# A change to a kernel

A Trainium2 kernel in raw Bass. Each change is traced through the code before it is run; then its result is given, and at the end why.

## The inputs

From the reference program:

~~~python
kernel_name = 'mk_macaron_d4_jaxref_r8_d0d5e8'
~~~

The reference program's inputs, by name, type and shape:

~~~text
L0_attn_src: float32 [16, 256, 128]
L0_attn_Wq: float32 [128, 128]
L0_attn_bq: float32 [128]
L0_attn_Wk: float32 [128, 128]
L0_attn_bk: float32 [128]
L0_attn_Wv: float32 [128, 128]
L0_attn_bv: float32 [128]
L0_attn_Wo: float32 [128, 128]
L0_attn_bo: float32 [128]
L0_ffn_wg: float32 [64, 128]
L0_ffn_shared_w1: float32 [768, 128]
L0_ffn_shared_w2: float32 [128, 384]
L0_ffn_expert_w1: float32 [64, 768, 128]
L0_ffn_expert_w2: float32 [64, 128, 384]
L1_attn_in_W: float32 [128, 128]
L1_attn_in_b: float32 [128]
L1_attn_log_dt: float32 [128]
L1_attn_C: float32 [128, 32, 2]
L1_attn_log_A_real: float32 [128, 32]
L1_attn_A_imag: float32 [128, 32]
L1_attn_D_skip: float32 [128]
L1_attn_glu_W: float32 [256, 128]
L1_attn_glu_b: float32 [256]
L1_attn_out_W: float32 [128, 128]
L1_attn_out_b: float32 [128]
L1_ffn_U1: float32 [128, 32]
L1_ffn_V1: float32 [32, 512]
L1_ffn_b1: float32 [512]
L1_ffn_U2: float32 [512, 32]
L1_ffn_V2: float32 [32, 128]
L1_ffn_b2: float32 [128]
L2_attn_Wq: float32 [128, 128]
L2_attn_Wk: float32 [128, 128]
L2_attn_Wv: float32 [128, 128]
L2_attn_Wo: float32 [128, 128]
L2_attn_global_token_indices: int32 [16]
L2_ffn_W1: float32 [512, 128]
L2_ffn_b1: float32 [512]
L2_ffn_W2: float32 [128, 512]
L2_ffn_b2: float32 [128]
L3_attn_ln_w: float32 [128]
L3_attn_ln_b: float32 [128]
L3_attn_in_proj_w: float32 [512, 128]
L3_attn_conv_w: float32 [256, 1, 4]
L3_attn_conv_b: float32 [256]
L3_attn_x_proj_w: float32 [40, 256]
L3_attn_dt_proj_w: float32 [256, 8]
L3_attn_dt_proj_b: float32 [256]
L3_attn_A_log: float32 [256, 16]
L3_attn_D: float32 [256]
L3_attn_out_proj_w: float32 [128, 256]
L3_ffn_qw: float32 [128, 128]
L3_ffn_qb: float32 [128]
L3_ffn_kw: float32 [128, 32]
L3_ffn_kb: float32 [32]
L3_ffn_vw: float32 [128, 32]
L3_ffn_vb: float32 [32]
L3_ffn_ow: float32 [128, 128]
L3_ffn_ob: float32 [128]
L3_ffn_gate_w: float32 [128, 8]
L3_ffn_w1: float32 [8, 128, 256]
L3_ffn_w2: float32 [8, 256, 128]
L3_ffn_norm1_w: float32 [128]
L3_ffn_norm2_w: float32 [128]
~~~

## The kernel

This version passes the check below. Parts that the changes do not touch are left out, as marked.

~~~python
from contextlib import ExitStack
import concourse.bass as bass
from concourse import mybir
F32 = mybir.dt.float32
BF16 = mybir.dt.bfloat16
U32 = mybir.dt.uint32
I32 = mybir.dt.int32
ALU = mybir.AluOpType
ACT = mybir.ActivationFunctionType
AX_X = mybir.AxisListType.X
P = 128
D = 128
TOKENS = 4096
SEQ = 256
TILES = TOKENS // P
TPG = 4
GROUPS = TILES // TPG
# ... lines 18 to 43 left out
    def sem(self, name):
        self.sems.append(self.nc.alloc_semaphore(f"{self.name}_{name}"))
        return self.sems[-1]
# ... lines 47 to 51 left out
def ahead(eng, n, unroll, front, body):
# ... lines 53 to 61 left out
    if n // unroll > 2:
        with eng.Fori(1, n // unroll - 1) as i:
            steps(i, False)
    steps(n // unroll - 1, True)
def stream(eng, n, unroll, step):
# ... lines 67 to 74 left out
    if n // unroll > 2:
        with eng.Fori(1, n // unroll - 1) as i:
            steps(i, False)
    steps(n // unroll - 1, True)
def each(eng, n, unroll, body):
    for u in range(unroll):
        body(0, u, u)
    with eng.Fori(1, n // unroll) as i:
# ... lines 83 to 89 left out
def hold(eng, mark, sem, value):
    eng.wait_ge(sem, value)
    eng.sem_inc(mark, 1)
# ... lines 93 to 95 left out
    def __init__(self, ph, c, name, n, y=None):
# ... lines 97 to 137 left out
class Carried:
    def __init__(self, sb):
        self.mv, self.y = sb("carried_mv", [P, TILES, 2]), sb("carried_y", [P, TILES])
# ... lines 141 to 172 left out
class Norms:
    def __init__(self, ph, c, first_tiles):
# ... lines 175 to 178 left out
        self.mv = c.carried.mv if roots else ph.sb("mv", [P, TILES, 2])
        self.y = c.carried.y if roots else ph.sb("ln_y", [P, TILES])
        self.todo = [t for t in range(self.head) if not roots], [t for t in range(self.head, TILES) if t not in done]
        self.rsqrt = [None if roots else Rsqrt(ph, c, "ln0", self.head, y=self.y[:, 0:self.head]),
                      Rsqrt(ph, c, "ln1", TILES - self.head, y=self.y[:, self.head:TILES])]
        self.st = ph.sb("st", [P, TILES, 6])
# ... lines 185 to 187 left out
    def dve(self, v, part):
# ... lines 189 to 199 left out
        a, b = ((0, self.head), (self.head, TILES))[part]
# ... lines 201 to 204 left out
    def wait(self, eng, last):
        part = self.part(last)
        if self.rsqrt[part] is not None:
            eng.wait_ge(self.rsqrt[part].solved, 1)
def weave(eng, n, unroll, group):
# ... lines 210 to 215 left out
    if n // unroll > 2:
        with eng.Fori(1, n // unroll - 1) as i:
            steps(i, False)
    steps(n // unroll - 1, True)
class Front:
    def __init__(self, ph, c, x, perm=None, norm=True, late=False):
# ... lines 222 to 229 left out
        self.turned = ph.sem("turned")
        self.xnT_ready = ph.sem("xnT_ready")
    def dve(self, v, k, p):
# ... lines 233 to 235 left out
        if k >= 2:
            hold(v, self.c.mark_v, self.turned, k - 1)
        self.nc.vector.tensor_copy(self.xn[p][:, :, 0:D], tiles4(self.x, k)).then_inc(self.rows_ready, TPG)
    def dve_rows(self, v, k, p):
        nc, mv, y = self.nc, self.norms.mv, self.norms.y
        if k >= 2:
            v.wait_ge(self.turned, k - 1)
# ... lines 243 to 256 left out
    def pe(self, pe, k, p):
# ... lines 258 to 262 left out
        m.then_inc(self.turned, 1)
    def act(self, a, k, p):
        a.wait_ge(self.turned, k + 1)
# ... lines 266 to 268 left out
def load_x(sp, c, w, n):
    a, b = ((0, TPG), (TPG, TILES))[n]
    sp.dma_start(c.x[:, a:b, :], w["x"].rearrange("(t p) d -> p t d", p=P)[:, a:b, :]).then_inc(c.x_in[n], 16)
def setup(nc, c, w, in_parts):
    with Phase(nc, "setup") as ph:
        made, out = ph.sem("made"), ph.sem("converted")
        below = ph.sb("below", [P, P])
        ti = ph.sb("ti", [P, TILES], I32)
# ... lines 277 to 294 left out
        def _(g):
# ... lines 296 to 306 left out
            nc.gpsimd.iota(ti[:, :], pattern=[[P, TILES]], base=0, channel_multiplier=1).then_inc(made, 1)
# ... lines 308 to 381 left out
HEAD = TILES // 2
# ... lines 383 to 391 left out
def lowrank_ffn(nc, c, name, w, cv=None):
    with Phase(nc, name) as ph:
# ... lines 394 to 414 left out
        def _(sp):
# ... lines 416 to 422 left out
            if cv:
                for s in range(cv.RING):
                    cv.load(sp, s)
# ... lines 426 to 648 left out
class RoutingApart:
    E, K, CAP = 8, 2, 1280
    DEPTH, LATE = 4, 4
    PER = 16 * TPG * K
    def __init__(self, ph, c, m, source, bank):
# ... lines 654 to 656 left out
        self.row = [ph.sb(f"row{i}", [P, TPG, m.R]) for i in range(self.DEPTH)]
        self.idx = [ph.sb(f"idx{i}", [P, TPG * K], U32) for i in range(self.DEPTH)]
        self.xT = [ph.sb(f"xT{i}", [P, GT]) for i in range(2)]
        self.read = [ph.sb(f"read{i}", [P, 2, TPG, E]) for i in range(2)]
# ... lines 661 to 666 left out
        self.before = [ph.sb(f"before{i}", [P, TPG, E], BF16) for i in range(2)]
# ... lines 668 to 673 left out
        self.paced_until = TILES // 2
# ... lines 675 to 684 left out
    def pool_start(self, g):
        g.sem_inc(self.rows_free, self.DEPTH)
        self.last_slot = g.to_reg(SLOTS - 1)
    def pool_row(self, g, n):
        g.wait_ge(self.scaled, TPG * (n + 1))
        if n >= self.DEPTH:
            g.wait_ge(self.sent[n % 2], self.PER * ((n - self.DEPTH) // 2 + 1))
        self.nc.gpsimd.tensor_copy(self.row[n % self.DEPTH][:, :, 0:D], tiles4(self.source, n)).then_inc(self.row_ready, 1)
# ... lines 693 to 697 left out
    def pool_tile(self, g, n, t):
        u = n % self.DEPTH
# ... lines 700 to 736 left out
    def dve_copy(self, v, b):
# ... lines 738 to 744 left out
        self.nc.vector.tensor_copy(self.read[k % 2][:, lo:hi, :, :].rearrange("p x t e -> p (x t e)"),
                                   self.bank[:, lo * n:hi * n]).then_inc(self.copied, 1)
    def dve_slots(self, v, b, n):
# ... lines 748 to 751 left out
        r3 = self.read[k % 2][:, 1, :, :]
# ... lines 753 to 760 left out
        V.tensor_copy(self.idx[n % self.DEPTH][:, :], self.slotf[:, :]).then_inc(self.idx_ready, 1)
# ... lines 762 to 790 left out
    def dve_weights(self, v, n):
        V, u, E = self.nc.vector, n % self.DEPTH, self.E
# ... lines 793 to 816 left out
    def act_exp(self, a, b):
        n = self.group(b, 5)
        if n is not None:
# ... lines 820 to 823 left out
            self.nc.scalar.activation(self.gates[:, :, :], self.read[k % 2][:, 0, :, :], ACT.Exp, scale=-1.0
# ... lines 825 to 862 left out
class FullAttention:
    NB, SUBS, LEAD, NX = 16, 8, 14, 7
    DK = 8
    def __init__(self, ph, c, wq, wk, wv, wo, bq=None, bk=None, bv=None, bo=None, addend=None, kept=None):
        def ring(name, n, shape, dt=F32):
            return [ph.sb(f"{name}{i}", shape, dt) for i in range(n)]
        self.nc, self.c, self.ph = ph.nc, c, ph
# ... lines 870 to 874 left out
        self.shift = ph.sb("shift", [P, TILES])
# ... lines 876 to 884 left out
        self.on, self.oT = ph.sb("on", [P, T]), ph.sb("oT", [P, T])
# ... lines 886 to 890 left out
        (self.made, self.shift_ready, self.rows, self.xb_ready, self.turned, self.xnT_ready, self.qk_done,
         self.qkT_ready, self.qk_in, self.v_done, self.v_ready) = (
            ph.sem(s) for s in ("made", "shift_ready", "rows", "xb_ready", "turned", "xnT_ready", "qk_done",
# ... lines 894 to 923 left out
    def strips(self, eng, n, made):
        eng.memset(self.qk[n][:, :, 0, :], 0.0).then_inc(made, 1)
        eng.memset(self.qk[n][:, :, 1, :], 1.0).then_inc(made, 1)
# ... lines 927 to 998 left out
    def dve_shift(self, v, part):
        a, b = ((0, self.norms.head), (self.norms.head, TILES))[part]
# ... lines 1001 to 1004 left out
    def dve_rows(self, v, n):
        self.norms.wait(v, 2 * n + 1)
        if n >= 2:
            v.wait_ge(self.turned, n - 1)
# ... lines 1009 to 1097 left out
    def act_normal(self, a, n):
        a.wait_ge(self.shift_ready, self.norms.part(2 * n + 1) + 1)
        if n >= 2:
            a.wait_ge(self.turned, n - 1)
# ... lines 1102 to 1105 left out
    def act_rows(self, a, n):
        a.wait_ge(self.turned, n + 1)
# ... lines 1108 to 1179 left out
    def pe_rows(self, pe, n):
# ... lines 1181 to 1187 left out
        m.then_inc(self.turned, 1)
# ... lines 1189 to 1360 left out
    def __init__(self, ph, w, kz, keep=None):
# ... lines 1362 to 1516 left out
class Routing:
    E, K, CAP, F = 64, 8, 160, 3
    DEPTH = 8
# ... lines 1520 to 1524 left out
    def __init__(self, ph, c, m, front, logits, hidden, out, kept=GROUPS):
# ... lines 1526 to 1530 left out
        self.row = [ph.sb(f"row{i}", [P, TPG, m.R]) for i in range(self.DEPTH)]
        self.idx = [ph.sb(f"idx{i}", [P, TPG, self.K], U32) for i in range(self.DEPTH)]
        self.full = [ph.sb(f"full{i}", [P, 1], I32) for i in range(self.DEPTH)]
# ... lines 1534 to 1543 left out
        self.before = [ph.sb(f"before{i}", [P, TPG, E], BF16) for i in range(2)]
# ... lines 1545 to 1547 left out
        self.st, self.mv = ph.sb("rst", [P, 2, 6]), ph.sb("rmv", [P, TILES, 2])
# ... lines 1549 to 1573 left out
    def pool_scatter(self, g, n, t, j, sent):
        u = n % self.DEPTH
# ... lines 1576 to 1578 left out
    def pool_send(self, g, n):
# ... lines 1580 to 1592 left out
        before = 0 if n < self.KNOWN else self.PER * (n - self.KNOWN)
        g.wait_ge(self.full_ready, n - self.SURE + 1)
        least = g.value_load(self.full[n % self.DEPTH][0:1, 0:1], min_val=0, max_val=TOKENS)
# ... lines 1596 to 1620 left out
    def dve_rows(self, v, n):
        a, u = TPG * n, n % self.DEPTH
# ... lines 1623 to 1657 left out
    def dve_weights(self, v, n):
        V, u, E = self.nc.vector, n % self.DEPTH, self.E
# ... lines 1660 to 1664 left out
    def dve_slots(self, v, n):
        V, u, E = self.nc.vector, n % self.DEPTH, self.E
# ... lines 1667 to 1693 left out
    def dve_full(self, v, n):
        k = n - self.SURE
        if 0 <= k < len(self.FIRST):
            v.wait_ge(self.line_in, 16 * (k + 1))
            self.step(v, self.nc.vector.tensor_reduce(self.most[:, :], self.line[k][:, :], AX_X, ALU.max))
            self.nc.vector.tensor_scalar(self.full[n % self.DEPTH][0:1, :], self.most[:, :], 0.0, float(self.CAP),
# ... lines 1700 to 1731 left out
    def pe_front(self, pe, n):
# ... lines 1733 to 1735 left out
        for t in range(TPG):
            ins = self.nc.tensor.transpose(self.front[:, t * P:(t + 1) * P], self.row[n % self.DEPTH][:, t, 0:D],
# ... lines 1738 to 1781 left out
class BlockAttention:
    NB, DK, B = 16, 16, 64
    QK_IN, MX_IN, RING = 80, 16, 5
    def __init__(self, ph, c, wq, wk, wv, wo, bq, bk, bv, bo):
# ... lines 1786 to 1799 left out
        self.on, self.oT = ph.sb("on", [P, T]), ph.sb("oT", [P, T])
# ... lines 1801 to 1803 left out
        (self.made, self.rows, self.xb_ready, self.turned, self.xnT_ready, self.qk_done,
         self.qkT_ready, self.v_done, self.v_ready) = (
            ph.sem(s) for s in ("made", "rows", "xb_ready", "turned", "xnT_ready", "qk_done",
# ... lines 1807 to 1876 left out
    def dve_rows(self, v, n):
        self.norms.wait(v, 2 * n + 1)
        if n >= 2:
            v.wait_ge(self.turned, n - 1)
# ... lines 1881 to 1962 left out
    def act_rows(self, a, n):
        a.wait_ge(self.turned, n + 1)
# ... lines 1965 to 2028 left out
    def pe_rows(self, pe, n):
# ... lines 2030 to 2034 left out
        m.then_inc(self.turned, 1)
# ... lines 2036 to 2302 left out
class Mixture:
    def __init__(self, nc, ctx, name, E):
        self.apart = E == 8
        self.E, self.R = E, D + (2 * E if self.apart else E + 1)
        self.rows = nc.dram_tensor(f"{name}_rows", (SLOTS, self.R), F32, kind="Internal").ap()
        if self.apart:
            self.all_tables = nc.dram_tensor(f"{name}_tables", (TABLES * TABLE, D), F32, kind="Internal").ap()
            self.tables = [self.all_tables[i * TABLE:(i + 1) * TABLE, :] for i in range(TABLES)]
        else:
            self.tables = [nc.dram_tensor(f"{name}_table{i}", (TABLE, D), F32, kind="Internal").ap()
# ... lines 2313 to 2325 left out
def clear(c, sp, name):
# ... lines 2327 to 2331 left out
    for t in m.tables:
        sp.dma_start(t[0:TOKENS, :].rearrange("(p n i) d -> p n (i d)", p=P, i=8),
                     c.nil[:, :].unsqueeze(1).to_broadcast([P, TILES // 8, 8 * D])).then_inc(m.tables_cleared, 16)
        sp.dma_start(t[TOKENS:, :].rearrange("(p i) d -> p (i d)", i=4),
                     c.nil[0:SUB, 0:4 * D]).then_inc(m.tables_cleared, 16)
def routing_alone(nc, c, name, w, m, mats, kernel, parts):
    with Phase(nc, name) as ph:
# ... lines 2339 to 2341 left out
        c.kz_of[kernel] = nc.dram_tensor(f"{kernel}_kernel", (D, W_KZ), F32, kind="Internal").ap()
# ... lines 2343 to 2423 left out
class Matrices:
    def __init__(self, ph, w1, w2, C1, KC, places):
        self.w1, self.w2, self.places = w1, w2, places
        self.t1 = [ph.sb(f"w1_{i}", [P, C1 * P]) for i in range(places)]
        self.t2 = [ph.sb(f"w2_{i}", [P, KC, D]) for i in range(places)]
        self.loaded = [ph.sem(f"loaded{i}") for i in range(places)]
# ... lines 2430 to 2434 left out
    def load_first(self, sp):
        for e in range(self.places):
            self.load(sp, e, e)
    LOADED = 32
def experts(nc, c, name, w, m, mats, E, C1, KC, A, gated, sub=SUB, U=4, unroll=None, kernel=None):
    rows, tables, apart = m.rows, m.tables, m.apart
    with Phase(nc, name) as ph:
# ... lines 2442 to 2445 left out
        stay = mats.places == E
        RING = 5 if U % 4 else 4
        assert U % RING == 0 and (unroll if stay else PER == 1 and mats.places == U)
# ... lines 2449 to 2459 left out
        turned, xe_ready, h_done, s_ready, g_ready, o_done, y_ready, idx_ready = (
            ph.sem(s) for s in ("turned", "xe_ready", "h_done", "s_ready", "g_ready", "o_done", "y_ready", "idx_ready"))
# ... lines 2462 to 2470 left out
        def _(sp):
            def load(i, u):
                n, p = U * i + u, u % U
                if not isinstance(n, int) or n >= U:
                    sp.wait_ge(y_ready, n - U + 1)
# ... lines 2476 to 2487 left out
        def _(pe):
# ... lines 2489 to 2493 left out
            def turn(i, u, n):
# ... lines 2495 to 2499 left out
                mm.then_inc(turned, 1)
# ... lines 2501 to 2509 left out
            def output(i, u, n):
                p = u % 2
                pe.wait_ge(g_ready, n + 1)
                if not isinstance(n, int) or n >= 2:
                    pe.wait_ge(y_ready, n - 1)
# ... lines 2515 to 2531 left out
        def _(a_):
            def copy(i, u, n):
                a_.wait_ge(turned, n + 1)
# ... lines 2535 to 2552 left out
        def _(v):
            def step(at):
# ... lines 2555 to 2568 left out
                nc.vector.tensor_tensor(y[u % RING][:, :, :], ob[p][0:sub, 0:A * D].rearrange("p (a d) -> p a d", a=A),
                                        row[u % U][:, :, bass.ds(D + expert(i, u), 1)].to_broadcast([sub, A, D]),
                                        ALU.mult).then_inc(y_ready, 1)
# ... lines 2572 to 2581 left out
        def _(g):
            last_row = g.to_reg((TABLES if apart else 1) * TABLE - 1)
            g.wait_ge(m.tables_cleared, m.TABLES_CLEARED)
            def step(at):
# ... lines 2586 to 2588 left out
                hold(g, c.mark_g, y_ready, n + 1)
# ... lines 2590 to 2604 left out
def combine(nc, c, name, tables):
    with Phase(nc, name) as ph:
        DEPTH = 4
        acc = [ph.sb(f"acc{i}", [P, TABLES, GT]) for i in range(DEPTH)]
        s01 = [ph.sb(f"s01{i}", [P, GT]) for i in range(2)]
        loaded = [ph.sem(f"loaded{i}") for i in range(DEPTH)]
# ... lines 2611 to 2614 left out
        def _(sp):
            def load(i, u):
                k = DEPTH * i + u
                if not isinstance(k, int) or k >= DEPTH:
                    sp.wait_ge(free, k - DEPTH + 1)
# ... lines 2620 to 2623 left out
            for u in range(DEPTH):
                load(0, u)
            with sp.Fori(1, GROUPS // DEPTH) as i:
                for u in range(DEPTH):
# ... lines 2628 to 2632 left out
        def _(v):
# ... lines 2634 to 2657 left out
            stream(v, GROUPS, DEPTH, step)
# ... lines 2659 to 2750 left out
def gqa_moe(nc, c, name, w, out=None):
    m = c.mixtures[name]
    with ExitStack() as ctx:
        src = ctx.enter_context(nc.sbuf_tensor(name + "_src", [P, TILES, D], F32))
# ... lines 2755 to 2759 left out
def grouped_attention(nc, c, name, w, src, m, mats):
    with Phase(nc, name) as ph:
# ... lines 2762 to 2768 left out
        LATE = at.NB - 2
# ... lines 2770 to 2853 left out
class Convolution:
# ... lines 2855 to 2860 left out
    def inputs(self, ph):
        self.u = ph.sb("u", [P, D, 48])
        self.yT = ph.sb("yT", [P, TILES, P])
# ... lines 2864 to 2867 left out
def lowrank_and_s4d(nc, c, ffn, name, w):
# ... lines 2869 to 2871 left out
    with Phase(nc, name) as outer:
        cv = Convolution(outer, c.kz_of[name])
        lowrank_ffn(nc, c, ffn, w, cv)
        with Phase(nc, name + "u") as inner:
            cv.inputs(inner)
            s4d_input(nc, c, name + "i", w, cv)
            s4d_mix(nc, c, name + "t", w, cv)
def state_kernel_alone(nc, c, ph, name, w):
    c.kz_of[name] = nc.dram_tensor(f"{name}_kernel", (D, W_KZ), F32, kind="Internal").ap()
# ... lines 2881 to 2894 left out
        sk.act_angles(a)
    @block.vector
    def _(v):
        for _ in sk.steps(v):
            pass
        for _ in sk.products(v):
            pass
def s4d_input(nc, c, name, w, cv):
    with Phase(nc, name) as ph:
        win, bin_, bo = ph.sb("win", [P, D]), ph.sb("bin", [P, D]), ph.sb("bo", [P, D])
        fr = Front(ph, c, c.x, perm=c.mirror)
        ub = [ph.bank(f"u{i}") for i in range(2)]
        weights, u_done, u_ready, x_ready, blank = (
            ph.sem(s) for s in ("weights", "u_done", "u_ready", "x_ready", "blank"))
        block = ph.block()
        @block.sync
        def _(sp):
            sp.dma_start(win[:, :], w["L1_attn_in_W"]).then_inc(weights, 16)
            for dst, src in ((bin_, "in_b"), (bo, "out_b")):
                sp.dma_start(dst[:, :], w["L1_attn_" + src][0, :].partition_broadcast(P)).then_inc(weights, 16)
        @block.gpsimd
        def _(g):
            fr.pool_start(g)
            nc.gpsimd.memset(cv.u[:, :, 0:16], 0.0).then_inc(blank, 1)
            g.wait_ge(weights, 48)
            for k in range(GROUPS):
                g.wait_ge(fr.rows_ready, TPG * (k + 1))
                xt = tiles4(c.x, k)
                nc.gpsimd.tensor_tensor(xt, xt, bo[:, :].unsqueeze(1).to_broadcast([P, TPG, D]), ALU.add
                                        ).then_inc(blank, 1)
        @block.vector
        def _(v):
            def residual(k):
                v.wait_ge(blank, k + 2)
                xt = tiles4(c.x, k)
                nc.vector.tensor_tensor(xt, xt, fr.xn[k % 2][:, :, :], ALU.add).then_inc(x_ready, 1)
            def inputs(k):
                v.wait_ge(u_done, k + 1)
                nc.vector.tensor_tensor(
                    cv.u[:, :, 16:48].rearrange("p d (q m) -> p m q d", q=2)[:, 2 * k:2 * k + 2, :, :],
                    ub[k % 2][:, :].rearrange("p (m q d) -> p m q d", m=2, q=2),
                    bin_[:, :].unsqueeze(1).unsqueeze(1).to_broadcast([P, 2, 2, D]), ALU.add).then_inc(u_ready, 1)
            fr.dve_start(v)
            for k in range(-2, GROUPS):
                if k + 2 < GROUPS:
                    if k + 2 >= 2:
                        v.wait_ge(x_ready, k + 1)
                    fr.dve_rows(v, k + 2, k % 2)
                if 0 <= k + 1 < GROUPS:
                    residual(k + 1)
                if k == 0:
                    v.wait_ge(weights, 48)
                if k >= 0:
                    inputs(k)
        @block.scalar
        def _(a):
            for k in range(GROUPS):
                fr.act(a, k, k % 2)
        @block.tensor
        def _(pe):
            def products(k):
                if k == 0:
                    pe.wait_ge(weights, 48)
                pe.wait_ge(fr.xnT_ready, k + 1)
                if k >= 2:
                    pe.wait_ge(u_ready, k - 1)
                for t in range(TPG):
                    m = nc.tensor.matmul(ub[k % 2][:, t * D:(t + 1) * D], fr.xnT[k % 2][:, t * P:(t + 1) * P], win[:, :],
                                         start=True, stop=True)
                m.then_inc(u_done, 1)
            for k in range(-1, GROUPS):
                if k + 1 < GROUPS:
                    fr.pe(pe, k + 1, (k + 1) % 2)
                if k >= 0:
                    products(k)
def s4d_mix(nc, c, name, w, cv):
    with Phase(nc, name) as ph:
        wg, wo, bg = ph.sb("wg", [P, 2 * D]), ph.sb("wo", [P, D]), ph.sb("bg", [P, 2])
        yb = [ph.bank(f"y{i}") for i in range(2)]
        DEPTH = 4
# ... lines 2975 to 2981 stand in the diff
        if mask:
            mask.within(ph)
        places = [range(8 * (k % 4) + k // 4, 8 * (k % 4) + k // 4 + 7, 2) for k in range(GROUPS)]
# ... lines 2985 to 2994 stand in the diff
                sp.dma_start(dst[:], w["L1_attn_" + src]).then_inc(weights, 16)
            if mask:
# ... lines 2997 to 3006 stand in the diff
                mask.pool()
            nx.pool(g)
        @block.vector
        def _(v):
            if mask:
                mask.dve(v)
            v.wait_ge(weights, 48)
            def gate(k):
                v.wait_ge(sg_ready, k + 1)
                nc.vector.scalar_tensor_tensor(out=vT[k % 2][:, :], in0=zb[k % 2][0][:, :], scalar=bg[:, 0:1],
                                               in1=sg[k % 2][:, :], op0=ALU.add, op1=ALU.mult).then_inc(v_ready, 1)
            def add(k):
                v.wait_ge(o_done, k + 1)
                xt = c.x[:, places[k].start:places[k].stop:2, :]
                nc.vector.tensor_tensor(xt, xt, ob[k % 2][:, :].rearrange("p (t d) -> p t d", t=TPG), ALU.add
                                        ).then_inc(o_free, 1)
            for k in range(-1, GROUPS):
                if k + 1 < GROUPS:
                    gate(k + 1)
                if k >= 0:
                    add(k)
                if k >= 1:
                    v.wait_ge(o_free, k)
                    nx.dve(v, k - 1)
                if k == 6:
                    nx.dve_root(v, 5)
            nx.dve_last(v)
        @block.scalar
        def _(a):
# ... lines 3036 to 3046 stand in the diff
                nc.scalar.activation(sg[k % 2][:, :], zb[k % 2][1][:, :], ACT.Sigmoid, bias=bg[:, 1:2]
                                     ).then_inc(sg_ready, 1)
        @block.tensor
        def _(pe):
            def convolve(n):
                if n >= 2:
                    pe.wait_ge(y_ready, n - 1)
                for g in range(4):
                    if g % 2 == 0:
                        pe.wait_ge(cv.loaded[2 * n + g // 2], 16)
                    for part in range(2):
                        for j in range(4):
                            ch = 16 * n + 4 * g + j
                            top = cv.top[ch // cv.CH % cv.RING][:, ch % cv.CH, :]
                            m = nc.tensor.matmul(yb[n % 2][32 * j:32 * j + 32, g * P:(g + 1) * P],
                                                 cv.u[:, ch, 16 - 16 * part:48 - 16 * part],
                                                 top[:, part * P:(part + 1) * P], start=(part == 0), stop=(part == 1),
                                                 tile_position=(0, 32 * j), skip_group_check=True)
                m.then_inc(y_done, 1)
            def halves(k):
                if k >= 2:
                    pe.wait_ge(v_ready, k - 1)
                for j in range(2):
                    m = nc.tensor.matmul(zb[k % 2][j][:, :], wg[:, j * D:(j + 1) * D],
                                         cv.yT[:, 4 * k:4 * k + 4, :].rearrange("p t n -> p (t n)"), start=True, stop=True)
                m.then_inc(z_done, 1)
            def output(k):
                pe.wait_ge(v_ready, k + 1)
                if k >= 2:
                    pe.wait_ge(o_free, k - 1)
                for t in range(TPG):
                    m = nc.tensor.matmul(ob[k % 2][:, t * D:(t + 1) * D], vT[k % 2][:, t * P:(t + 1) * P], wo[:, :],
                                         start=True, stop=True)
                m.then_inc(o_done, 1)
# ... lines 3081 to 3088 stand in the diff
                    halves(k + 1)
                output(k)
def mamba(nc, c, name, w):
    c.carried.take()
    with Phase(nc, name + "m") as ph:
        CC, N, RK = 2, 16, 8
        STEPS = GROUPS * N
        SPG = GT // SEQ
        QUARTER = N // 4
        EDGE = 1e30
        edges = (slice(SEQ, SEQ + 1), slice(0, GT, SEQ))
        def rows_of(n, shape=None, dt=F32):
            return [ph.sb(f"{n}{i}", shape or [P, GT], dt) for i in range(2)]
        win, xpw, dtw, wo = ph.sb("win", [P, 512]), ph.sb("xpw", [P, CC, P]), ph.sb("dtw", [RK, 256]), ph.sb(
            "wo", [P, CC, D])
        lnw, lnb, cw, cb = ph.sb("lnw", [P, 1]), ph.sb("lnb", [P, 1]), ph.sb("cw", [P, CC, 4]), ph.sb("cb", [P, CC])
        dtb, al, dd = ph.sb("dtb", [P, CC]), ph.sb("al", [P, CC, N]), ph.sb("dd", [P, CC])
        sel, taps = ph.sb("sel", [P, N, P], BF16), ph.sb("taps", [P, CC, 4, P])
        st, mv = ph.sb("st", [P, TILES, 6]), ph.sb("mv", [P, TILES, 2])
        spans = ((0, TPG), (TPG, TILES))
        var = [ph.sb(f"var{i}", [P, 2, b - a]) for i, (a, b) in enumerate(spans)]
        rs = [Rsqrt(ph, c, f"ln{i}", 2 * (b - a)) for i, (a, b) in enumerate(spans)]
        gain, shift, shift2 = (ph.sb(n, [P, TILES]) for n in ("gain", "shift", "shift2"))
        xn, xnT = rows_of("xn", [P, TPG, D]), rows_of("xnT")
        xpad = rows_of("xpad", [P, SPG, SEQ + 3])
        ra, ve, yT = rows_of("ra"), rows_of("ve"), rows_of("yT")
        zs, xs, dl = ([rows_of(f"{n}{j}") for j in range(CC)] for n in ("zs", "xs", "dl"))
        DB, HH = 4, 3
        du = rows_of("du", [P, CC, GT])
        db, hh, hc = ([ph.sb(f"{n}{i}", [P, CC * GT]) for i in range(r)] for n, r in (("db", DB), ("hh", HH), ("hc", 2)))
        bs = [ph.sb(f"bs{q}", [P, QUARTER, GT]) for q in range(4)]
        dbc, rest, parts = ph.sb("dbc", [P, GT]), ph.sb("rest", [P, GT]), rows_of("parts", None, BF16)
        b_rows = [nc.dram_tensor(f"{name}_b{i}", (N, GT), F32, kind="Internal").ap() for i in range(2)]
        mb, cbk = ph.bank("misc"), ph.bank("c")
        dA = [ph.pair(f"dA{i}") for i in range(2)]
        yb = [ph.bank(f"y{i}") for i in range(CC)]
        halves = [slice(j * GT, (j + 1) * GT) for j in range(CC)]
        first_xz, first_conv, first_dt = (mb[:, :], dA[1][:, halves[1]], yb[0][:, :], yb[1][:, :]), (
            mb[:, :], dA[1][:, halves[0]]), (mb[:, :], cbk[:, :])
        weights, taps_in, made, padded, turned_taps, rates, negated, relued, first_db, z_read = (
            ph.sem(s) for s in ("weights", "taps_in", "made", "padded", "turned_taps", "rates", "negated", "relued", "first_db",
                                "z_read"))
        WEIGHTS = 160
        stats, moments, variances, scaled, rows_ready, turned, xnT_ready, x_ready = (
            ph.sem(s) for s in ("stats", "moments", "variances", "scaled", "rows_ready", "turned", "xnT_ready", "x_ready"))
        xz_done, xz_read, conv_done, conv_read, silu_z, xs_ready, dbc_done, dbc_ready, dt_done, dt_read = (
            ph.sem(s) for s in ("xz_done", "xz_read", "conv_done", "conv_read", "silu_z", "xs_ready", "dbc_done",
                                "dbc_ready", "dt_done", "dt_read"))
        exped, soft, split, rest_ready, parts_ready, stored, dl_ready, du_ready, edge = (
            ph.sem(s) for s in ("exped", "soft", "split", "rest_ready", "parts_ready", "stored", "dl_ready", "du_ready",
                                "edge"))
        loaded = [ph.sem(f"loaded{q}") for q in range(4)]
        db_ready, dA_ready, h_ready, c_done, hc_ready, summed, yy, y_ready, o_done, o_free = (
            ph.sem(s) for s in ("db_ready", "dA_ready", "h_ready", "c_done", "hc_ready", "summed", "yy", "y_ready", "o_done",
                                "o_free"))
        nx = Following(ph, c, FOLLOWING[:2], 2 * TPG)
        block = ph.block()
        @block.sync
        def _(sp):
            sp.dma_start(cw[:], w["L3_attn_conv_w"]).then_inc(taps_in, 16)
            for dst, src in ((lnw, "ln_w"), (lnb, "ln_b"), (win, "in_proj_w"), (cb, "conv_b"),
                             (xpw, "x_proj_w"), (dtw, "dt_proj_w"), (dtb, "dt_proj_b"), (al, "A_log"), (dd, "D"),
                             (wo, "out_proj_w")):
                sp.dma_start(dst[:], w["L3_attn_" + src]).then_inc(weights, 16)
            for k in range(GROUPS):
                sp.wait_ge(dbc_ready, k + 1)
                if k >= 2:
                    for q in range(4):
                        sp.wait_ge(loaded[q], 16 * (k - 1))
                sp.dma_start(b_rows[k % 2], dbc[32:32 + N, :]).then_inc(stored, 16)
                sp.wait_ge(stored, 16 * (k + 1))
                for q in range(4):
                    if k >= 1:
                        sp.wait_ge(db_ready, N * (k - 1) + QUARTER * (q + 1) - 1)
                    sp.dma_start(bs[q][:, :, :], b_rows[k % 2][QUARTER * q:QUARTER * (q + 1), :].partition_broadcast(P)
                                 ).then_inc(loaded[q], 16)
        @block.gpsimd
        def _(g):
            G = nc.gpsimd
            def split_rows(k, q):
# ... lines 3169 to 3199 left out
            def gate_output(k):
                for j in range(CC):
                    g.wait_ge(yy, CC * k + j + 1)
                    G.tensor_tensor(yT[j][:, :], yT[j][:, :], zs[j][k % 2][:, :], ALU.mult).then_inc(y_ready, 1)
# ... lines 3204 to 3229 left out
        def _(a):
            A = nc.scalar
            def rows(k, tiles=range(TPG)):
# ... lines 3233 to 3235 left out
                if k >= 2:
                    a.wait_ge(turned, k - 1)
# ... lines 3238 to 3241 left out
            def turned_rows(k):
                a.wait_ge(turned, k + 1)
# ... lines 3244 to 3252 left out
            def read_xz(k, j):
# ... lines 3254 to 3257 left out
                else:
                    dst, src = zs[j - CC][k % 2][:, :], mb[:, :]
                    if k >= 2:
                        a.wait_ge(y_ready, CC * (k - 1))
# ... lines 3262 to 3377 left out
        def _(v):
# ... lines 3379 to 3422 left out
            def gather(k):
# ... lines 3424 to 3426 left out
                for j in range(CC):
                    V.scalar_tensor_tensor(out=yT[j][:, :], in0=xs[j][k % 2][:, :], scalar=dd[:, j:j + 1], in1=yb[j][:, :],
# ... lines 3429 to 3475 left out
        def _(pe):
            T = nc.tensor
            def turn(k):
# ... lines 3479 to 3487 left out
                m.then_inc(turned, 1)
# ... lines 3489 to 3496 left out
            def convolve(k, j, places):
                if 0 in places:
# ... lines 3499 to 3503 left out
                for q in places:
                    m = T.matmul(out, taps[:, j, q, :], xpad[j][:, :, q:q + SEQ], start=(q == 0), stop=(q == 3))
                if 3 in places:
# ... lines 3507 to 3532 left out
            def output(k):
                pe.wait_ge(y_ready, CC * (k + 1))
# ... lines 3535 to 3537 left out
                for t in range(TPG):
                    for j in range(CC):
                        m = T.matmul(mb[:, t * D:(t + 1) * D], yT[j][:, t * P:(t + 1) * P], wo[:, j, :],
# ... lines 3541 to 3604 left out
def program(nc, w, out, which=range(11)):
    Phase.left = []
    with ExitStack() as ctx:
# ... lines 3608 to 3610 left out
        c.x = sb("x_state", [P, TILES, D])
# ... lines 3612 to 3615 left out
        c.token_id, c.expert_id = sb("token_id", [P, TILES]), sb("expert_id", [P, 64])
# ... lines 3617 to 3692 left out
def kernel(**inputs):
# ... lines 3694 to 3698 left out
    for name, a in layouts(inputs).items():
        arrays[f"in_{name}"] = a
        w[name] = nc.dram_tensor(f"in_{name}", a.shape, mybir.dt.from_np(a.dtype), kind="ExternalInput").ap()
    out = nc.dram_tensor("out", (TOKENS, D), F32, kind="ExternalOutput").ap()
# ... lines 3703 to 3705 left out
~~~

## The check

Each version is built for the chip and then run in the instruction-level simulator with its race detector on. The run must end, and the outputs must be finite and agree with the reference within bounds. A version can fail by a data race, a semaphore race, a deadlock, NaN or inf, wrong values, a read of memory that it has not written, or a refusal by the build. The simulator fills memory that was never written with NaN and refuses most reads of bytes that still belong to an earlier tile.

## Change 1, to the kernel above

~~~diff
--- before.py
+++ after.py
@@ -2975,7 +2975,8 @@
         ys = [ph.sb(f"ys{i}", [P, 4, P]) for i in range(DEPTH)]
         sg, vT = ([ph.sb(f"{n}{i}", [P, GT]) for i in range(2)] for n in ("sg", "vT"))
         zb, ob = [[ph.bank(f"z{i}{j}") for j in range(2)] for i in range(2)], [ph.bank(f"o{i}") for i in range(2)]
-        moved = [ph.sem(f"moved{i}") for i in range(DEPTH)]
+        turned = nc.dram_tensor(f"{name}_turned", (D, TILES * P), F32, kind="Internal").ap()
+        written, moved = [ph.sem(f"written{i}") for i in range(2)], ph.sem("moved")
         weights, y_done, y_ready, z_done, sg_ready, v_ready, o_done, o_free = (
             ph.sem(s) for s in ("weights", "y_done", "y_ready", "z_done", "sg_ready", "v_ready", "o_done", "o_free"))
         mask = c.mask if c.mask and not c.mask.made else None
@@ -2985,10 +2986,13 @@
         nx = Following(ph, c, places[:GROUPS - 1], TPG * 2)
         block = ph.block()
         BANKS = D // 16
-        def move(eng, n, places):
-            for g in places:
-                ch = 16 * n + 4 * g
-                eng.dma_start(cv.yT[ch:ch + 4, :, :], ys[n % DEPTH][:, g, :]).then_inc(moved[n % DEPTH], 16)
+        def write(sp, n):
+            sp.dma_start(turned[16 * n:16 * n + 16, :].rearrange("(g j) (s t) -> (j s) g t", g=4, t=P),
+                         ys[n % DEPTH][:, :, :]).then_inc(written[n % 2], 16)
+        def read(sp, n):
+            sp.wait_ge(written[n % 2], 16 * (n // 2 + 1))
+            sp.dma_start(cv.yT[16 * n:16 * n + 16, :, :].rearrange("c s t -> c (s t)"), turned[16 * n:16 * n + 16, :]
+                         ).then_inc(moved, 16)
         @block.sync
         def _(sp):
             for dst, src in ((wg, "glu_W"), (wo, "out_W"), (bg, "glu_b")):
@@ -2997,10 +3001,13 @@
                 mask.sp(sp, w)
             for n in range(BANKS):
                 sp.wait_ge(y_ready, n + 1)
+                write(sp, n)
                 for s in (cv.RING + 2 * n, cv.RING + 2 * n + 1):
                     if s < cv.CHUNKS:
                         cv.load(sp, s)
-                move(sp, n, (0, 1))
+                if n:
+                    read(sp, n - 1)
+            read(sp, BANKS - 1)
         @block.gpsimd
         def _(g):
             if mask:
@@ -3036,11 +3043,9 @@
             for n in range(BANKS):
                 a.wait_ge(y_done, n + 1)
                 if n >= DEPTH:
-                    a.wait_ge(moved[n % DEPTH], 64 * (n // DEPTH))
+                    a.wait_ge(written[n % 2], 16 * ((n - DEPTH) // 2 + 1))
                 nc.scalar.activation(ys[n % DEPTH][:, :, :].rearrange("p g t -> p (g t)"), yb[n % 2][:, :], ACT.Gelu
                                      ).then_inc(y_ready, 1)
-                a.wait_ge(y_ready, n + 1)
-                move(a, n, (2, 3))
             a.wait_ge(weights, 48)
             for k in range(GROUPS):
                 a.wait_ge(z_done, k + 1)
@@ -3081,8 +3086,7 @@
             for n in range(BANKS):
                 convolve(n)
             pe.wait_ge(weights, 48)
-            for i in range(DEPTH):
-                pe.wait_ge(moved[i], 64 * BANKS // DEPTH)
+            pe.wait_ge(moved, 16 * BANKS)
             halves(0)
             for k in range(GROUPS):
                 if k + 1 < GROUPS:
~~~

### Trace

1. Hunks in order.
   - Hunk 1: the four `moved` semaphores become two `written[i]` and one `moved`. A DRAM tensor `turned`, shape (128, 4096) F32, is added.
   - Hunk 2: `move` (SBUF `ys` to SBUF `cv.yT`) is replaced by `write` (`ys` to `turned`) and `read` (`turned` to `cv.yT`).
   - Hunk 3: the sync loop issues `write(sp, n)` before the `cv.load` calls, then `read(sp, n - 1)`, with one last `read(sp, BANKS - 1)`.
   - Hunk 4: the scalar engine's reuse wait on `ys` moves to `written[n % 2]`. Its own `y_ready` wait and its DMAs are removed.
   - Hunk 5: the tensor engine waits once, `moved` >= 16 * BANKS.

2. Constants. `D` is 128, so `BANKS` is 8. `DEPTH` is 4, `TILES` 32, `P` 128. `TILES * P` is 4096, so one channel row of `turned` holds 16 KiB. `ys[i]` is [128, 4, 128]. `cv.yT` is [128, 32, 128], one channel per partition.

3. Does the write put each value where the old move put it? `convolve` writes `yb[n % 2][32 * j:32 * j + 32, g * P:(g + 1) * P]` for `ch = 16 * n + 4 * g + j`. Partition 32j+s, column block g, therefore holds channel 16n+4g+j, tile s. The old `move` sent `ys[..][:, g, :]` to `cv.yT[ch:ch + 4, :, :]`, the same meaning. In the new pattern `"(g j) (s t) -> (j s) g t"`, g=4 gives j=4 and t=128 gives s=32. Strides in elements are g 16384, j 4096, s 128, t 1. The group (j s) needs j's stride to equal 32 * 128 = 4096, which it does. The result is 128 steps of 128, then g, then t: shape [128, 4, 128], equal to `ys`. Row 16n+4g+j, column 128s+t receives `ys[32j+s, g, t]`. The mapping is right.

4. Does the read restore it? `cv.yT[16 * n:16 * n + 16, :, :].rearrange("c s t -> c (s t)")` merges s (stride 128) and t (stride 1) into 4096 contiguous elements on 16 partitions. The source is 16 rows of 4096. Column 128s+t of row c lands in `yT[c, s, t]`. The eight reads cover partitions 0..127, each once, and each write fills all 16 x 4096 elements that its read takes. No byte of `turned` is read unwritten, provided that read n follows write n.

5. Are the operands legal? On the SBUF side both DMAs take partitions from dim 0 alone; the later dims stay inside a row. The write's pieces are 512 B runs. The Trainium skill's DMA page warns of later dims stepping partitions on the SBUF side; the step over channel groups is on the DRAM side here. Both dtypes are F32, so no cast falls on the sync queue. Descriptor counts are small: 128 * 4 = 512 runs for a write, far below the limit on each engine.

6. Is read n ordered after write n? Both are issued by the sync engine, which gives no completion order: the DMA page of the Trainium skill says that two DMAs on one queue are unordered and that only the full semaphore count is proof. The code has `sp.wait_ge(written[n % 2], 16 * (n // 2 + 1))`. For n=0 this is `written[0]` >= 16, for n=3 `written[1]` >= 32, for n=7 `written[1]` >= 64. Write 7 is the fourth on `written[1]`, so 64 is its full count.

7. Can partial increments of two writes on one semaphore meet a wait early? Writes 0 and 2 share `written[0]`. Program order on sync is: iteration 0 write 0; iteration 1 write 1, then read 0, which waits `written[0]` >= 16; iteration 2 write 2. Write 2 is issued only after all 16 increments of write 0. In the middle, write 5 comes after read 3 in iteration 4, which waited `written[1]` >= 32. At the end, write 7 comes after read 5 in iteration 6, which waited 48. The two writes that can be in flight together have different parity. The two semaphores close this.

8. Does the scalar engine reuse `ys` safely? `written[n % 2]` >= `16 * ((n - DEPTH) // 2 + 1)`. For n=4: `written[0]` >= 16, write 0 done. n=5: `written[1]` >= 16, write 1. n=6: `written[0]` >= 32, write 2, which last read `ys[2]`. n=7: `written[1]` >= 32, write 3. By step 7, 32 on a semaphore can only be its first two complete writes. Parity of n and n-4 agrees, since `DEPTH` is even.

9. What did the removed `a.wait_ge(y_ready, n + 1)` guard? It held the scalar engine's own DMA until its activation had landed. That DMA is gone. The remaining DMA is on sync, after `sp.wait_ge(y_ready, n + 1)`. Successive activations go to different `ys` slots, and the next user of a slot takes the wait of step 8. `y_ready` is incremented by the activations alone in the shown lines, so its count means what it did. The tensor engine still waits `y_ready` >= n-1 before rewriting `yb[n % 2]`: `convolve(2)` waits 1, which is activation 0. Nothing else loses an order.

10. Deadlock? The activation at n=4 needs write 0, which needs `y_ready` >= 1 only. Write 3 needs activation 3 and sync having passed read 1 in iteration 2, which needs write 1. The `cv.load` calls lie between the write and the read; the body of `load` is left out, but at the call the order after `y_ready` >= n+1 is unchanged, and the load follows no wait that it did not follow before. Each read waits for a write already issued, whose data was ready. No cycle exists.

11. Does the tensor engine see all of `cv.yT`? `pe.wait_ge(moved, 16 * BANKS)` is 128; eight reads of 16 give exactly 128. Several reads may be in flight on `moved`, which is harmful only for an intermediate wait; the sole wait asks for the total, so every increment must have come. `halves(0)` then reads `cv.yT[:, 0:4, :]`, all 128 channels. No other printed line of this phase writes or reads `cv.yT`.

12. Semaphores at the end of the phase. `written[0]` and `written[1]` end at 64 and sync waits for both finals in reads 6 and 7; `moved` is waited in full. No increment stays pending. The semaphore count falls from four to three. The cleanup code of `Phase` is left out.

13. Names. `turned` is a local in `s4d_mix`, and no other use of the name in that function exists in the printed lines. The old list `moved[i]` has no user left: its three uses are all in the diff. The DRAM tensor is built as `c.kz_of` and `b_rows` are, with `kind="Internal"` and `.ap()`. SBUF does not grow.

14. Weighing. No fault was found. The riskiest new access is the read of `turned` behind a write on the same queue; it is closed by `sp.wait_ge(written[n % 2], 16 * (n // 2 + 1))` together with the alternation of two semaphores. The residue is the unseen `Phase` code and `load`. The forecast is that the version passes.

Verdict before the run: it passes the check (chance of passing: 91 in 100).

### Result

The version passed the check. It also gave the right result on a Trainium2 chip.

## Why change 1 passed

A near version failed with a semaphore race:

~~~text
SemaphoreRace: SP (I-10064) waits for semaphore $117 l1at_written >= 16, which can be met by SP (I-10056) (incremented it to 16) and also by SP (I-10060) (incremented it to 32): on hardware the wait may pass after either.
~~~

From that version to this one:

~~~diff
--- before.py
+++ after.py
@@ -2977,5 +2977,5 @@
         zb, ob = [[ph.bank(f"z{i}{j}") for j in range(2)] for i in range(2)], [ph.bank(f"o{i}") for i in range(2)]
         turned = nc.dram_tensor(f"{name}_turned", (D, TILES * P), F32, kind="Internal").ap()
-        written, moved = ph.sem("written"), ph.sem("moved")
+        written, moved = [ph.sem(f"written{i}") for i in range(2)], ph.sem("moved")
         weights, y_done, y_ready, z_done, sg_ready, v_ready, o_done, o_free = (
             ph.sem(s) for s in ("weights", "y_done", "y_ready", "z_done", "sg_ready", "v_ready", "o_done", "o_free"))
@@ -2989,7 +2989,7 @@
         def write(sp, n):
             sp.dma_start(turned[16 * n:16 * n + 16, :].rearrange("(g j) (s t) -> (j s) g t", g=4, t=P),
-                         ys[n % DEPTH][:, :, :]).then_inc(written, 16)
+                         ys[n % DEPTH][:, :, :]).then_inc(written[n % 2], 16)
         def read(sp, n):
-            sp.wait_ge(written, 16 * (n + 1))
+            sp.wait_ge(written[n % 2], 16 * (n // 2 + 1))
             sp.dma_start(cv.yT[16 * n:16 * n + 16, :, :].rearrange("c s t -> c (s t)"), turned[16 * n:16 * n + 16, :]
                          ).then_inc(moved, 16)
@@ -3044,5 +3044,5 @@
                 a.wait_ge(y_done, n + 1)
                 if n >= DEPTH:
-                    a.wait_ge(written, 16 * (n - DEPTH + 1))
+                    a.wait_ge(written[n % 2], 16 * ((n - DEPTH) // 2 + 1))
                 nc.scalar.activation(ys[n % DEPTH][:, :, :].rearrange("p g t -> p (g t)"), yb[n % 2][:, :], ACT.Gelu
                                      ).then_inc(y_ready, 1)
~~~

It could most easily have broken at the wait in `read`. In trip 1 the sync engine issues `write(sp, 1)` before `read(sp, 0)`, so two writes to `turned` can be in flight when write 0's count is tested.

In the near version both writes raised one `written`, and read 0 waited for 16. The message names that wait: `l1at_written >= 16` could be met by I-10056, which brought it to 16, or I-10060, which brought it to 32. These are likely write 0, write 1 and read 0's wait. The rule is in the message and in the Trainium skill's DMA page: two DMAs in flight on one semaphore can fill each other's count, so read 0 could fetch rows that write 0 had not landed.

Here `then_inc(written[n % 2], 16)` puts writes 0 and 1 on different semaphores, and read n waits `16 * (n // 2 + 1)` on its own. Write 2, which shares `written[0]`, is issued after read 0 waited for 16; write 7 comes after read 5 waited for 48. The scalar engine's wait has matching parity because `DEPTH` is 4: at n=4 it needs 16 on `written[0]`, at n=7 32 on `written[1]`. `moved` may be shared by reads in flight, since its only wait asks for all 128.

The trace in hindsight. Step 7 decided it: it listed which writes can be in flight together and showed that they never share a semaphore, which is exactly what the near version lacked. Step 8 carried the same count to the scalar engine, and step 11 cleared `moved`.



Step 10 left the body of `cv.load` unread and step 12 the cleanup code of `Phase`; the simulator pass settles both for that check, and the separate chip run gave the right result.

To carry over. When a DMA write and its dependent read are staggered by one trip on a queue, list which writes can be in flight at each wait and check that each write on its semaphore that the wait does not count is ordered after the wait or after the increments that it counts.
